# Rescheduling the last batch's routing, the router-weight transpose and the bias additions around the first expert outputs in the expert stage

A Trainium2 kernel in raw Bass, reviewed for correctness before it was run.

## The reference

~~~python
import numpy as np
import jax
import jax.numpy as jnp
def _softmax(x, axis=-1):
    return jax.nn.softmax(x, axis=axis)
def _gelu(x):
    return jax.nn.gelu(x, approximate=True)
def _silu(x):
    return jax.nn.silu(x)
def _sigmoid(x):
    return jax.nn.sigmoid(x)
def _layernorm(x, axis=-1, eps=1e-05):
    m = jnp.mean(x, axis=axis, keepdims=True)
    v = jnp.var(x, axis=axis, keepdims=True)
    return (x - m) / jnp.sqrt(v + eps)
def _scatter_add(tgt, idx, src, axis=0):
    return tgt.at[idx].add(src)
def _segment_sum(src, seg, n):
    return jax.ops.segment_sum(src, seg, n)
kernel_name = 'mk_sandwich_d1_jaxref_r8_bacea6'
def setup_inputs(seed: int=0):
    np.random.seed(seed)
    _w = jnp.asarray
    def _L0_attn_setup():
        import jax, jax.numpy as jnp
        import numpy as np
        B, S, D_MODEL = (2, 256, 128)
        NUM_HEADS, ATTN_DIM = (16, 64)
        key = jax.random.key(seed)
        ks = jax.random.split(key, 9)
        scale = 1.0 / np.sqrt(D_MODEL)
        states = jax.random.normal(ks[0], (B, S, D_MODEL), dtype=jnp.float32)
        Wq = jax.random.normal(ks[1], (D_MODEL, NUM_HEADS * ATTN_DIM), dtype=jnp.float32) * scale
        bq = jnp.zeros((NUM_HEADS * ATTN_DIM,), dtype=jnp.float32)
        Wk = jax.random.normal(ks[2], (D_MODEL, NUM_HEADS * ATTN_DIM), dtype=jnp.float32) * scale
        bk = jnp.zeros((NUM_HEADS * ATTN_DIM,), dtype=jnp.float32)
        Wv = jax.random.normal(ks[3], (D_MODEL, NUM_HEADS * ATTN_DIM), dtype=jnp.float32) * scale
        bv = jnp.zeros((NUM_HEADS * ATTN_DIM,), dtype=jnp.float32)
        Wo = jax.random.normal(ks[4], (NUM_HEADS * ATTN_DIM, D_MODEL), dtype=jnp.float32) * scale
        bo = jnp.zeros((D_MODEL,), dtype=jnp.float32)
        return {'states': states, 'Wq': Wq, 'bq': bq, 'Wk': Wk, 'bk': bk, 'Wv': Wv, 'bv': bv, 'Wo': Wo, 'bo': bo}
    _L0_attn_in = _L0_attn_setup()
    def _L0_ffn_setup():
        import jax, jax.numpy as jnp
        import numpy as np
        import math
        D = 128
        H = 16
        E = 8
        TOPK = 2
        LAT = D // 2
        KPH = LAT // H
        HD = D // H
        def _forward(hs, q_w, q_b, k_w, k_b, v_w, v_b, o_w, o_b, router_w, router_b, w1, b1, w2, b2):
            B, S, _ = hs.shape
            Q = (hs @ q_w + q_b).reshape(B, S, H, HD).transpose(0, 2, 1, 3)
            K = (hs @ k_w + k_b).reshape(B, S, H, KPH).transpose(0, 2, 1, 3)
            V = (hs @ v_w + v_b).reshape(B, S, H, KPH).transpose(0, 2, 1, 3)
            scores = jnp.einsum('bhsk,bhtk->bhst', Q[..., :KPH], K) / math.sqrt(KPH)
            attn = jax.nn.softmax(scores, axis=-1)
            ao = jnp.einsum('bhst,bhtv->bhsv', attn, V)
            ao = ao.transpose(0, 2, 1, 3).reshape(B, S, H * KPH)
            ao = jnp.concatenate([ao, jnp.zeros((B, S, D - LAT), ao.dtype)], axis=-1)
            mla_out = ao @ o_w + o_b
            probs = jax.nn.softmax(mla_out @ router_w + router_b, axis=-1)
            topw, topi = jax.lax.top_k(probs, TOPK)
            topw = topw / (topw.sum(-1, keepdims=True) + 1e-08)
            combine = jnp.sum(jax.nn.one_hot(topi, E, dtype=probs.dtype) * topw[..., None], axis=-2)
            h1 = jnp.einsum('bsd,edf->ebsf', mla_out, w1) + b1[:, None, None, :]
            h1 = jax.nn.gelu(h1, approximate=False)
            h2 = jnp.einsum('ebsf,efd->ebsd', h1, w2) + b2[:, None, None, :]
            moe_out = jnp.einsum('bse,ebsd->bsd', combine, h2)
            return hs + 0.3 * moe_out
        key = jax.random.key(seed)
        ks = jax.random.split(key, 16)
        s = 0.02
        inp = {'hidden_states': jax.random.normal(ks[0], (2, 256, D), jnp.float32), 'q_w': jax.random.normal(ks[1], (D, D), jnp.float32) * s, 'q_b': jnp.zeros((D,), jnp.float32), 'k_w': jax.random.normal(ks[2], (D, LAT), jnp.float32) * s, 'k_b': jnp.zeros((LAT,), jnp.float32), 'v_w': jax.random.normal(ks[3], (D, LAT), jnp.float32) * s, 'v_b': jnp.zeros((LAT,), jnp.float32), 'o_w': jax.random.normal(ks[4], (D, D), jnp.float32) * s, 'o_b': jnp.zeros((D,), jnp.float32), 'router_w': jax.random.normal(ks[5], (D, E), jnp.float32) * s, 'router_b': jnp.zeros((E,), jnp.float32), 'w1': jax.random.normal(ks[6], (E, D, 2 * D), jnp.float32) * s, 'b1': jnp.zeros((E, 2 * D), jnp.float32), 'w2': jax.random.normal(ks[7], (E, 2 * D, D), jnp.float32) * s, 'b2': jnp.zeros((E, D), jnp.float32)}
        return inp
    _L0_ffn_in = _L0_ffn_setup()
    _d = {'L0_attn_states': _L0_attn_in['states'], 'L0_attn_Wq': _L0_attn_in['Wq'], 'L0_attn_bq': _L0_attn_in['bq'], 'L0_attn_Wk': _L0_attn_in['Wk'], 'L0_attn_bk': _L0_attn_in['bk'], 'L0_attn_Wv': _L0_attn_in['Wv'], 'L0_attn_bv': _L0_attn_in['bv'], 'L0_attn_Wo': _L0_attn_in['Wo'], 'L0_attn_bo': _L0_attn_in['bo'], 'L0_ffn_q_w': _L0_ffn_in['q_w'], 'L0_ffn_q_b': _L0_ffn_in['q_b'], 'L0_ffn_k_w': _L0_ffn_in['k_w'], 'L0_ffn_k_b': _L0_ffn_in['k_b'], 'L0_ffn_v_w': _L0_ffn_in['v_w'], 'L0_ffn_v_b': _L0_ffn_in['v_b'], 'L0_ffn_o_w': _L0_ffn_in['o_w'], 'L0_ffn_o_b': _L0_ffn_in['o_b'], 'L0_ffn_router_w': _L0_ffn_in['router_w'], 'L0_ffn_router_b': _L0_ffn_in['router_b'], 'L0_ffn_w1': _L0_ffn_in['w1'], 'L0_ffn_b1': _L0_ffn_in['b1'], 'L0_ffn_w2': _L0_ffn_in['w2'], 'L0_ffn_b2': _L0_ffn_in['b2']}
    _x0 = _d['L0_attn_states']
    _d['L0_attn_states'] = jax.random.normal(jax.random.fold_in(jax.random.key(seed), 1), (4, 1024, 128), dtype=_x0.dtype)
    del _x0
    return _d
def reference(L0_attn_states, L0_attn_Wq, L0_attn_bq, L0_attn_Wk, L0_attn_bk, L0_attn_Wv, L0_attn_bv, L0_attn_Wo, L0_attn_bo, L0_ffn_q_w, L0_ffn_q_b, L0_ffn_k_w, L0_ffn_k_b, L0_ffn_v_w, L0_ffn_v_b, L0_ffn_o_w, L0_ffn_o_b, L0_ffn_router_w, L0_ffn_router_b, L0_ffn_w1, L0_ffn_b1, L0_ffn_w2, L0_ffn_b2):
    def _L0_attn_ref(states, Wq, bq, Wk, bk, Wv, bv, Wo, bo):
        import jax, jax.numpy as jnp
        import numpy as np
        B, S, D_MODEL = (2, 256, 128)
        NUM_HEADS, ATTN_DIM = (16, 64)
        b, s, _ = states.shape
        h, d = (NUM_HEADS, ATTN_DIM)
        def proj(W, bias):
            y = jnp.tanh(states @ W + bias)
            return y.reshape(b, s, h, d).transpose(0, 2, 1, 3)
        q, k, v = (proj(Wq, bq), proj(Wk, bk), proj(Wv, bv))
        alpha = jnp.einsum('bhqd,bhkd->bhqk', q, k) / jnp.sqrt(jnp.float32(d))
        causal = jnp.tril(jnp.ones((s, s), dtype=bool))
        alpha = jnp.where(causal, alpha, jnp.finfo(jnp.float32).min)
        alpha = jax.nn.softmax(alpha, axis=-1)
        ctx = jnp.einsum('bhqk,bhkd->bhqd', alpha, v)
        ctx = ctx.transpose(0, 2, 1, 3).reshape(b, s, h * d)
        return jnp.tanh(ctx @ Wo + bo)
    def _L0_ffn_ref(hidden_states, q_w, q_b, k_w, k_b, v_w, v_b, o_w, o_b, router_w, router_b, w1, b1, w2, b2):
        import jax, jax.numpy as jnp
        import numpy as np
        import math
        D = 128
        H = 16
        E = 8
        TOPK = 2
        LAT = D // 2
        KPH = LAT // H
        HD = D // H
        def _forward(hs, q_w, q_b, k_w, k_b, v_w, v_b, o_w, o_b, router_w, router_b, w1, b1, w2, b2):
            B, S, _ = hs.shape
            Q = (hs @ q_w + q_b).reshape(B, S, H, HD).transpose(0, 2, 1, 3)
            K = (hs @ k_w + k_b).reshape(B, S, H, KPH).transpose(0, 2, 1, 3)
            V = (hs @ v_w + v_b).reshape(B, S, H, KPH).transpose(0, 2, 1, 3)
            scores = jnp.einsum('bhsk,bhtk->bhst', Q[..., :KPH], K) / math.sqrt(KPH)
            attn = jax.nn.softmax(scores, axis=-1)
            ao = jnp.einsum('bhst,bhtv->bhsv', attn, V)
            ao = ao.transpose(0, 2, 1, 3).reshape(B, S, H * KPH)
            ao = jnp.concatenate([ao, jnp.zeros((B, S, D - LAT), ao.dtype)], axis=-1)
            mla_out = ao @ o_w + o_b
            probs = jax.nn.softmax(mla_out @ router_w + router_b, axis=-1)
            topw, topi = jax.lax.top_k(probs, TOPK)
            topw = topw / (topw.sum(-1, keepdims=True) + 1e-08)
            combine = jnp.sum(jax.nn.one_hot(topi, E, dtype=probs.dtype) * topw[..., None], axis=-2)
            h1 = jnp.einsum('bsd,edf->ebsf', mla_out, w1) + b1[:, None, None, :]
            h1 = jax.nn.gelu(h1, approximate=False)
            h2 = jnp.einsum('ebsf,efd->ebsd', h1, w2) + b2[:, None, None, :]
            moe_out = jnp.einsum('bse,ebsd->bsd', combine, h2)
            return hs + 0.3 * moe_out
        return _forward(hidden_states, q_w, q_b, k_w, k_b, v_w, v_b, o_w, o_b, router_w, router_b, w1, b1, w2, b2)
    x = L0_attn_states
    x = x + _layernorm(_L0_attn_ref(_layernorm(x, axis=-1), L0_attn_Wq, L0_attn_bq, L0_attn_Wk, L0_attn_bk, L0_attn_Wv, L0_attn_bv, L0_attn_Wo, L0_attn_bo), axis=-1)
    x = x + _layernorm(_L0_ffn_ref(_layernorm(x, axis=-1), L0_ffn_q_w, L0_ffn_q_b, L0_ffn_k_w, L0_ffn_k_b, L0_ffn_v_w, L0_ffn_v_b, L0_ffn_o_w, L0_ffn_o_b, L0_ffn_router_w, L0_ffn_router_b, L0_ffn_w1, L0_ffn_b1, L0_ffn_w2, L0_ffn_b2), axis=-1)
    return x
_drawn_inputs = setup_inputs
def setup_inputs(seed=0):
    import zlib
    import numpy as np
    out = dict(_drawn_inputs(seed))
    spreads = {'L0_attn_bq': (0.0, 0.364),
     'L0_attn_bk': (0.0, 0.8),
     'L0_attn_bv': (0.0, 0.1),
     'L0_attn_bo': (0.0, 0.1),
     'L0_ffn_q_b': (0.0, 0.8),
     'L0_ffn_k_b': (0.0, 0.8),
     'L0_ffn_v_b': (0.0, 0.8),
     'L0_ffn_o_b': (0.0, 0.8),
     'L0_ffn_router_b': (0.0, 0.8),
     'L0_ffn_b1': (0.0, 0.8),
     'L0_ffn_b2': (0.0, 0.8)}
    factors = {'L0_ffn_q_w': 8.0,
     'L0_ffn_k_w': 8.0,
     'L0_ffn_v_w': 8.0,
     'L0_ffn_o_w': 8.0,
     'L0_ffn_router_w': 8.0,
     'L0_ffn_w1': 8.0,
     'L0_ffn_w2': 8.0}
    for name, (base, spread) in spreads.items():
        noise = np.random.default_rng([zlib.crc32(name.encode()), seed]).standard_normal(out[name].shape)
        drawn = base * np.exp(spread * noise) if base else spread * noise
        out[name] = jnp.asarray(drawn.astype(out[name].dtype))
    for name, factor in factors.items():
        out[name] = (out[name] * factor).astype(out[name].dtype)
    return out
~~~

## The kernel before

This version passed the check below.

Parts that the change does not touch are left out, as marked.

~~~python
from contextlib import ExitStack
import concourse.bass as bass
from concourse import mybir
F32 = mybir.dt.float32
F16 = mybir.dt.float16
BF16 = mybir.dt.bfloat16
U32 = mybir.dt.uint32
ALU = mybir.AluOpType
ACT = mybir.ActivationFunctionType
AX = mybir.AxisListType
P = 128
B, S, D = 4, 1024, 128
T = S // P
NT = B * T
HALF = 512
H1, DH = 16, 64
PAIRS = H1 // 2
N1 = B * PAIRS
WSCALE = 64.0
H2, KD = 16, 4
LAT = H2 * KD
GH = 4
GROUPS = H2 // GH
N2 = B * GROUPS
PARTS = 3
ROWS = 32
TOPROWS = PARTS
PRODUCTS = 6
E, F = 8, 256
FC = F // P
EPS = 1e-5
LOWEST = -3.4e38
CAUSAL = [
# ... lines 34 to 39 left out
WIDTH = [1024, 1024, 1024, 1024, 512]
QSLOT, KSLOT, VSLOT, OSLOT, NSLOT = 0, 2, 4, 6, 8
# ... lines 42 to 56 left out
def build(nc, states, Wq, bq, Wk, bk, Wv, bv, Wo, bo, q_w, q_b, k_w, k_b, v_w, v_b, o_w, o_b,
# ... lines 58 to 60 left out
    q_dram, k_dram = (nc.dram_tensor(f"latent_{name}", (B, GROUPS, ROWS, GH, S), BF16, kind="Internal").ap()
                                for name in ("q", "k"))
    with ExitStack() as ctx:
        def sb(name, shape, dt=F32):
            return ctx.enter_context(nc.sbuf_tensor(name, shape, dt))
        def sem(name):
            return ctx.enter_context(nc.semaphore(name))
# ... lines 68 to 72 left out
        psum = ctx.enter_context(nc.psum_tensor("psum", [P, 8 * HALF], F32))
        def bank(n, count=1):
            return psum[:, n * HALF:(n + count) * HALF]
        X = sb("X", [P, NT, D])
# ... lines 77 to 98 left out
        ARENA, TOP = 38400, 3 * E * F
# ... lines 100 to 111 left out
        ROW_FILLS = 4
# ... lines 113 to 127 left out
        SPREAD = {2: bank(2, 2), 0: bank(4, 2)}
        REST = (slice(16, P), slice(1, 16))
        consts0, consts = sem("consts0"), sem("consts")
        SMALL = 4 + 5 + 2 * KD
# ... lines 132 to 169 left out
        with nc.Block() as block:
            @block.sync
            def _(sp):
# ... lines 173 to 180 left out
                for t, bias in ((2, bv), (0, bq), (1, bk)):
                    sp.dma_start(w_in[0:1, t, :], bias.rearrange("(a n) -> a n", a=1)).then_inc(first_got, 16)
                HD = D // H2
                for dst, src in ((w_lat_in[:, 0:LAT], q_w.rearrange("d (h r) -> d h r", r=HD)[:, :, 0:KD]),
# ... lines 185 to 209 left out
            def _(pool):
                nc.gpsimd.memset(w_first[0:1, 1, :], 0.0).then_inc(first_clear, 1)
                nc.gpsimd.memset(ident[:, :], 0.0).then_inc(consts0, 1)
                pool.wait_ge(consts0, 1)
                nc.gpsimd.affine_select(out=ident[:, :], in_=ident[:, :], compare_op=ALU.not_equal, fill=1.0,
# ... lines 215 to 218 left out
                state_deviation(pool, 0)
                nc.gpsimd.memset(acc[:, T:, 0:1], 1.0).then_inc(consts, 1)
                nc.gpsimd.memset(ones, 1.0).then_inc(consts, 1)
                nc.gpsimd.memset(minus_one[:, :, :], -1.0).then_inc(ones_set, 1)
                nc.gpsimd.memset(zero_rows[0:ROWS, :], 0.0).then_inc(rows_filled, 1)
                nc.gpsimd.memset(minus_rows[0:ROWS, :], -1.0).then_inc(rows_filled, 1)
                nc.gpsimd.tensor_copy(identb[:, :], ident[:, :]).then_inc(consts, 1)
                pool.wait_ge(consts, 6)
            @block.vector
# ... lines 228 to 297 left out
        SC = bank(0, 4).rearrange("p (s c) -> p s c", s=2)
        PJ = bank(4, 2)
        OUT = bank(6, 2)
# ... lines 301 to 313 left out
        PAIR_DMAS = 3
        SUM_LO, SUM_HI = 4, 7
        NORM_FROM = PAIRS + 2
        NORMED = N1 - NORM_FROM
        PEELED = 4
        FILLS_IN = 1
        AHEAD_FROM = N1 - 4
# ... lines 321 to 361 left out
        def first_sync(sp):
# ... lines 363 to 379 left out
            def fill_rows():
                sp.wait_ge(rows_filled, 2)
                for dram, first in ((q_dram, zero_rows), (k_dram, minus_rows)):
                    for rows, src in ((slice(0, TOPROWS), first), (slice(TOPROWS + PRODUCTS * KD, ROWS), zero_rows)):
                        count = (rows.stop - rows.start) * GH
                        sp.dma_start(dram[:, :, rows, :, :].rearrange("b g r j t -> (r j) (b g) t"),
                                     src[0:count, :].unsqueeze(1).to_broadcast([count, N2, S])).then_inc(rows_set, 16)
            def pair(i, par, last=False, norm=False):
                if not at_least_int(i, N1 - 2):
# ... lines 389 to 396 left out
        def first_tensor(pe):
# ... lines 398 to 463 left out
            def denominators(n, par):
# ... lines 465 to 472 left out
                for half in range(2):
# ... lines 474 to 477 left out
                    last.then_inc(den_done, 1)
            def output(n, par):
                if at_least_int(n, N1 - 2):
                    w_now = W_all[:, n % PAIRS, OSLOT:, :]
# ... lines 482 to 572 left out
        def first_scalar(act):
# ... lines 574 to 607 left out
            def pair(i, par, last=False, norm=False):
# ... lines 609 to 622 left out
                if norm:
                    t = i - NORM_FROM
                    wait_apart(act, acc_added, i - 2)
                    nc.scalar.activation(tile, one_tile(acc, t), ACT.Tanh, scale=1.0 / WSCALE).then_inc(tile_tanh, 1)
                exp(i, 2)
                if last:
# ... lines 629 to 640 left out
            def first_queries_keys():
                act.wait_ge(qk_ps, 2)
                nc.scalar.activation(qk, PJ, ACT.Identity, bias=b_lat[:, 0:1]).then_inc(qk_ready, 2)
                act.wait_ge(qk_ready, 2)
                first_part(0)
# ... lines 646 to 652 left out
            def take_states(b):
                states_hi(act, b, PJ)
                begin_acc(b)
            nc.scalar.copy(b1T[:, :], bank(7)[:, 0:E * FC]).then_inc(a0s, 1)
            nc.scalar.copy(b_lat[:, :], bank(7)[:, E * FC:E * FC + 1]).then_inc(a0s, 1)
            begin_acc(0)
            for t in range(2):
                half = slice(t * LAT, (t + 1) * LAT)
                nc.scalar.copy(w_lat[:, half].rearrange("p (g d j) -> p g d j", g=GROUPS, d=KD),
                               w_lat_in[:, half].rearrange("p (g j d) -> p g d j", g=GROUPS, d=KD)).then_inc(a0s, 1)
            value_tanh(0, 0)
            tanh(0, 0, 0)
# ... lines 665 to 673 left out
        def first_gpsimd(pool):
# ... lines 675 to 684 left out
            def inverse_deviation(t):
# ... lines 686 to 688 left out
                nc.gpsimd.tensor_tensor(tile_rstd, tile_rstd, mhalf[:, 0:1], ALU.pow).then_inc(tile_pow, 1)
                nc.gpsimd.tensor_copy(one_tile(acc, t), ob_b[:, :]).then_inc(tile_reset, 1)
            def split_wo():
                pool.wait_ge(wo_got, 16)
# ... lines 693 to 711 left out
        def first_vector(dve):
# ... lines 713 to 726 left out
            def read_denominators(n):
                for half in range(2):
                    dve.wait_ge(den_done, 2 * n + half + 1)
                    now = slice(half * HALF, (half + 1) * HALF)
                    nc.vector.transpose(denT[:, now], PJ[:, now]).then_inc(den_read, 1)
# ... lines 732 to 758 left out
            def hi_first(i, par):
                dve.wait_ge(exp_done, 5 * i + 2)
                p = probs[1]
                nc.vector.tensor_tensor(sums[par][:, :, HALF:], p[:, :, 0:HALF], p[:, :, HALF:], ALU.add).then_inc(sum_hi, 1)
            def hi_second(i, par, half):
                if half == 0:
                    dve.wait_ge(exp_done, 5 * i + 3)
                dve.wait_ge(sum_hi, SUM_HI * i + 1 + half)
                v = sums[par][:, :, HALF:]
                nc.vector.tensor_tensor(v, v, probs[2][:, :, half * HALF:(half + 1) * HALF], ALU.add).then_inc(sum_hi, 1)
            def hi_third(i, par, m):
                if m == 0:
# ... lines 771 to 904 left out
        LEFT = NT - NORMED
# ... lines 906 to 913 left out
        STORES = 2 * PARTS
# ... lines 915 to 927 left out
        SLOT = [bank(0, 2), bank(2, 2), bank(4, 2)]
        AHEAD = [bank(0, 2), bank(2, 2), bank(6, 2)]
        OT, SPARE = bank(6), bank(7)
        ITEMS = 32
        LEAD = 22
        LEFT_AT, LEFT_NORM_AT = 2, 18
        MOMENTS_AT, LATER_MOMENTS_AT, ALL_MOMENTS_AT = 14, 8, 16
        LAST_MOMENTS_AT = 22
        TOPS_AT, OUTPUTS_AT = (28, 12), (20, 4)
        COPIED_AT = (17, 1)
        AO_AT, PROJECT_AT, LAST_PROJECT_AT = (6, 22), 14, 27
        HS_AT, QK_AT, LV_AT = (6, 14), (22, 6), 14
# ... lines 940 to 962 left out
        def maxima_ahead(pe, first, end):
            for m in range(first, end):
# ... lines 965 to 971 left out
                elif m >= 3 and m % 2 == 1:
                    pe.wait_ge(gap_ready, (m - 3) // 2 + 1)
                elif m >= 3:
                    pe.wait_ge(top_done, tops_by(0, m - 3))
                dst = AHEAD[m % 3]
# ... lines 977 to 982 left out
        def keep_busy(pe, count, dst=PJ):
            for _ in range(count):
                nc.tensor.matmul(dst[:, 0:P], ident[:, :], ident[:, :], start=True, stop=True, skip_group_check=True)
        def differences_ahead(act, first, end):
            for k in range(first, end):
# ... lines 988 to 1016 left out
        SPLITS_AT = {8: (0, (0, 1)), 9: (0, (2,)), 12: (1, (0, 1)), 13: (1, (2,))}
        BEGINS = {1: 1, 3: 2, 7: 3}
        ENDS = {2: 1, 6: 2, 10: 3}
        def piece(u, at):
            return u - at if at <= u < at + GH else None
        TC = P // E
        EARLY = B - 1
# ... lines 1024 to 1029 left out
        w1_e = [a4a.take(F, F16).rearrange("p (h f) -> p h f", h=2) for _ in range(2)]
        w2_e = [a4a.take(FC * D, F16).rearrange("p (h c d) -> p h c d", h=2, c=FC) for _ in range(2)]
        cw = a4a.take(E * NT).rearrange("p (e t) -> p e t", e=E)
        c_tok = a4a.take(NT * E).rearrange("p (t e) -> p t e", t=NT)
# ... lines 1034 to 1036 left out
        picked = a4a.take(NT * E).rearrange("p (t e) -> p t e", t=NT)
        b2_diag = a4a.take(TC * D).rearrange("p (t d) -> p t d", t=TC)
        a4b = Arena(a2.at, xT_end - 2 * S)
        mT_b = [*(a4b.take(S) for _ in range(EARLY)), a4.take(S)]
        cT = Arena(xT_end - S, xT_end).take(2 * P)
        a4g, a4v, a4p = Arena(probs_end, probs_end + 2 * S), Arena(qk_end - 2 * S, qk_end), Arena(xT_end, xT_end + 4 * S)
        act_f32 = [[at.take(S) for _ in range(FC)] for at in (a4g, a4p)]
        act_hi = [[at.take(S // 2, F16) for _ in range(FC)] for at in (a4v, a4p)]
        act_lo = [[at.take(S // 2, F16) for _ in range(FC)] for at in (a4v, a4p)]
        HP = [bank(0, 2), bank(2, 2)]
        YP = [bank(4, 2), bank(6, 2)]
        TURNED = YP[0]
        LOGITS, LAST_LOGITS = [bank(n)[:, 0:GH * E] for n in (4, 5)], SPARE[:, 0:T * E]
        READY_AT, READY_STEP = 12, 6
        mT_ps, mT_ready, mhi_ready, mlo_ready = sem("mT_ps"), sem("mT_ready"), sem("mhi_ready"), sem("mlo_ready")
        lg_ps, lg_ready, exp4, cen4, d4, cw_ready = (sem("lg_ps"), sem("lg_ready"), sem("exp4"), sem("cen4"), sem("d4"),
                                                     sem("cw_ready"))
        w1_ready = [sem(f"w1_ready{m}") for m in range(2)]
        w2_ready = [sem(f"w2_ready{m}") for m in range(2)]
        h_done, gelu_done, y_done, y_added = sem("h_done"), sem("gelu_done"), sem("y_done"), sem("y_added")
        act_split = sem("act_split")
        diag_clear, cT_ps, cT_ready, b2_done, b2_added = (sem("diag_clear"), sem("cT_ps"), sem("cT_ready"), sem("b2_done"),
                                                          sem("b2_added"))
        stats5, pow5, rstd5, normed5, out_ready = (sem("stats5"), sem("pow5"), sem("rstd5"), sem("normed5"),
                                                   sem("out_ready"))
        dve_normed5, b2_in, stored = sem("dve_normed5"), sem("b2_in"), sem("stored")
        last_out_ready = sem("last_out_ready")
        N4 = E * B
        LOWS_SHARED = 3
        BIASES_AT = 2
        HT = T // 2
        def low(eng, ops, b):
            eng.wait_ge(mhi_ready, 2 * b + 2)
            upto(eng, mlo_ready, b)
            ops.tensor_tensor(mT[:, 1, b * S:(b + 1) * S], mT_b[b], mT[:, 0, b * S:(b + 1) * S], ALU.subtract
                              ).then_inc(mlo_ready, 1)
        def low_act(eng, ops, n, slot, halves=range(FC)):
            for c in halves:
                if c == 0 and isinstance(n, int) and 0 < n <= LOWS_SHARED:
                    eng.wait_ge(act_split, FC * n)
                eng.wait_ge(gelu_done, FC * n + c + 1)
                ops.tensor_tensor(act_lo[slot][c], act_f32[slot][c], act_hi[slot][c], ALU.subtract).then_inc(act_split, 1)
        def over_e(col):
# ... lines 1080 to 1082 left out
        FIRST_TILES, LAST_TILES = slice(0, EARLY * T), slice(EARLY * T, NT)
# ... lines 1084 to 1086 left out
            sp.dma_start(w1_e[par], w1_parts[:, bass.ds(e, 1), :, :].rearrange("p a h f -> p (a h) f")
                         ).then_inc(w1_ready[par], 16)
            sp.dma_start(w2_e[par].rearrange("p h c d -> p h (c d)"),
                         w2_parts[:, bass.ds(e, 1), :, :].rearrange("p a h f -> p (a h) f")).then_inc(w2_ready[par], 16)
        def exponentials(act, k):
            act.wait_ge(cen4, k + 1)
            v = logits[:, tiles_of(k), :]
            nc.scalar.activation(v, v, ACT.Exp).then_inc(exp4, 1)
        def one_step(dve, steps, ins):
            steps.done(ins)
            steps.now()
        def take_turned(dve, b, h):
            src = TURNED[:, h * HALF:(h + 1) * HALF]
            dve.wait_ge(mT_ps, 2 * b + h + 1)
            nc.vector.tensor_copy(mT_b[b][:, h * HALF:(h + 1) * HALF], src).then_inc(mT_ready, 1)
            nc.vector.tensor_copy(half_batch(mT[:, 0, :], b, h), src).then_inc(mhi_ready, 1)
        def take_half_logits(dve, b, h):
            dve.wait_ge(lg_ps, 2 * b + h + 1)
            at = b * T + GH * h
            nc.vector.tensor_tensor(logits[:, at:at + GH, :], LOGITS[h].rearrange("p (t e) -> p t e", t=GH),
                                    wide(rb_b[:, :], GH), ALU.add).then_inc(lg_ready, 1)
        def centred(dve, steps, k):
            now = tiles_of(k)
            dve.wait_ge(lg_ready, 2 * EARLY + k)
            one_step(dve, steps, nc.vector.tensor_reduce(row_top[:, now], logits[:, now, :], AX.X, ALU.max))
            nc.vector.tensor_tensor(logits[:, now, :], logits[:, now, :], over_e(row_top[:, now]), ALU.subtract
# ... lines 1113 to 1132 left out
                sp.wait_ge(out_ready, b + 1)
                store_out(b * T, T)
            sp.wait_ge(last_out_ready, 1)
            store_out((B - 2) * T, T)
            sp.wait_ge(last_out_ready, 2)
            store_out((B - 1) * T + HT, HT)
            sp.wait_ge(last_out_ready, 3)
            store_out((B - 1) * T, HT)
            sp.wait_ge(stored, 16 * (B + 1))
        def third_tensor(pe, turn_last_outputs, turn_last_ao, project_last):
            def turn_last():
                pe.wait_ge(proj_added, 2 * B)
                pe.wait_ge(lg_ready, 2 * EARLY)
                for t in range(T):
                    last = nc.tensor.transpose(TURNED[:, t * P:(t + 1) * P], acc[:, EARLY * T + t, :], ident[:, :])
                    if t % GH == GH - 1:
                        last.then_inc(mT_ps, 1)
            def route_last():
                pe.wait_ge(mT_ready, 2 * B)
                for t in range(T):
                    last = nc.tensor.matmul(LAST_LOGITS[:, t * E:(t + 1) * E], mT_b[EARLY][:, t * P:(t + 1) * P],
                                            w_router[:, :], start=True, stop=True, skip_group_check=True)
                last.then_inc(lg_ps, 1)
            def hidden_half(e, par, b, c):
                n = B * e + b
                if isinstance(e, int) and e == 0 and b == 0:
                    pe.wait_ge(e_done, ITEMS * N2)
                elif c == 0 and isinstance(n, int) and n == B:
                    pe.wait_ge(cT_ready, 1)
                else:
                    pe.wait_ge(gelu_done, FC * (n - 1) + c + 1)
                for half in range(2):
                    tok = slice(b * S + half * HALF, b * S + (half + 1) * HALF)
                    passes = ((0, 0), (0, 1), (1, 0))
                    for m, (w, x) in enumerate(passes):
                        last = nc.tensor.matmul(HP[c][:, half * HALF:(half + 1) * HALF],
                                                w1_e[par][:, w, c * P:(c + 1) * P], mT[:, x, tok],
                                                start=(m == 0), stop=(m == 2))
                last.then_inc(h_done, 1)
            def hidden_inputs(e, par, b):
                if b == 0:
                    pe.wait_ge(w1_ready[par], 16 * (e // 2 + 1))
                if isinstance(e, int) and e == 0:
                    pe.wait_ge(mlo_ready, b + 1)
            def hidden(e, par, b):
                hidden_inputs(e, par, b)
                for c in range(FC):
                    hidden_half(e, par, b, c)
            def output(n, par, slot):
                pe.wait_ge(act_split, FC * (n + 1))
                if isinstance(n, int) and n == 0:
                    pe.wait_ge(mT_ready, 2 * B)
                    pe.wait_ge(mhi_ready, 2 * B)
                elif isinstance(n, int) and n == 1:
                    pe.wait_ge(raw_copied, 2 * N2)
                    pe.wait_ge(lg_ready, 2 * EARLY + 1)
                elif isinstance(n, int) and BIASES_AT < n <= BIASES_AT + B:
                    pe.wait_ge(b2_added, n - BIASES_AT)
                else:
                    pe.wait_ge(y_added, n - 1)
                pe.wait_ge(w2_ready[par], 16 * (n // (2 * B) + 1))
                for t in range(T):
                    tok = slice(t * P, (t + 1) * P)
                    for c in range(FC):
                        passes = ((act_hi, 0), (act_hi, 1), (act_lo, 0))
                        for m, (h, w) in enumerate(passes):
                            last = nc.tensor.matmul(YP[slot][:, tok], h[slot][c][:, tok], w2_e[par][:, w, c, :],
                                                    start=(c == 0 and m == 0), stop=(c == FC - 1 and m == 2))
                last.then_inc(y_done, 1)
            def turn_weights():
                pe.wait_ge(cw_ready, 2)
                pe.wait_ge(gelu_done, FC * B - 1)
                for k in range(2):
                    last = nc.tensor.transpose(HP[0][:, k * P:(k + 1) * P],
                                               c_tok[:, k * TC:(k + 1) * TC, :].rearrange("p t e -> p (t e)"), ident[:, :])
                last.then_inc(cT_ps, 1)
            def bias(b):
                pe.wait_ge(y_added, BIASES_AT + b)
                if b == 0:
                    pe.wait_ge(b2_in, 16 * TC)
                    pe.wait_ge(cT_ready, 1)
                k, at = b * T // TC, b * T % TC
                for half in range(2):
                    first = at + half * T // 2
                    last = nc.tensor.matmul(YP[(b + 1) % 2][:, half * HALF:(half + 1) * HALF], cT[:, k * P:(k + 1) * P],
                                            b2_diag[:, first:first + T // 2, :].rearrange("p t d -> p (t d)"),
                                            start=True, stop=True)
                last.then_inc(b2_done, 1)
            def expert(e, par, biases=False):
                for b in range(B):
                    hidden(e, par, b)
                    output(B * e + b - 1, par if b > 0 else 1 - par, (b - 1) % 2)
                    if biases and b < B - 1:
                        bias(b + 1)
            hidden_inputs(0, 0, 0)
            hidden_half(0, 0, 0, 0)
            turn_last_outputs()
            hidden_half(0, 0, 0, 1)
            turn_last_ao()
            hidden_inputs(0, 0, 1)
            hidden_half(0, 0, 1, 0)
            project_last()
            hidden_half(0, 0, 1, 1)
            turn_last()
            hidden_inputs(0, 0, 2)
            hidden_half(0, 0, 2, 0)
            route_last()
            output(0, 0, 0)
            hidden_half(0, 0, 2, 1)
            output(1, 0, 1)
            hidden(0, 0, 3)
            turn_weights()
            output(2, 0, 0)
            bias(0)
            expert(1, 1, biases=True)
            with pe.Fori(1, E // 2) as k:
                for par in range(2):
                    expert(2 * k + par, par)
            pe.wait_ge(gelu_done, FC * (N4 - 1) + 1)
            keep_busy(pe, 8, HP[0])
            output(N4 - 1, 1, 1)
        def third_scalar(act, copy_last_outputs, copy_last_ao):
            def unit_half(e, b, c):
                n = B * e + b
                if c == 0 and (not isinstance(n, int) or n >= 2):
                    act.wait_ge(y_done, n - 1)
                wait_apart(act, h_done, FC * n + c + 1)
                at = FC * e + c
                bias = b1T[:, at:at + 1] if isinstance(e, int) else b1T[:, bass.ds(at, 1)]
                nc.scalar.activation(act_hi[b % 2][c], HP[c], ACT.Gelu, scale=1.0 / WSCALE, bias=bias)
                nc.scalar.activation(act_f32[b % 2][c], HP[c], ACT.Gelu, scale=1.0 / WSCALE, bias=bias).then_inc(gelu_done, 1)
            def unit(e, b):
                for c in range(FC):
                    unit_half(e, b, c)
            def normed(b, tiles):
                act.wait_ge(rstd5, 2 * b + 2)
                for t in range(b * T, b * T + tiles):
                    last = nc.scalar.activation(hs[:, t, :], hs[:, t, :], ACT.Identity, scale=rstd[:, t:t + 1],
                                                bias=shift[:, t:t + 1])
                last.then_inc(normed5, 1)
            copy_last_outputs()
            unit_half(0, 0, 0)
            copy_last_ao()
            unit_half(0, 0, 1)
            unit(0, 1)
            unit(0, 2)
            exponentials(act, 1)
            unit(0, 3)
            act.wait_ge(cT_ps, 1)
            nc.scalar.copy(cT, HP[0][:, 0:2 * P]).then_inc(cT_ready, 1)
            for b in range(B):
                unit(1, b)
            with act.Fori(2, E) as e:
                for b in range(B):
                    unit(e, b)
            for b in range(B - 1):
                normed(b, T)
            normed(B - 1, HT)
        def third_gpsimd(pool):
            low_act(pool, nc.gpsimd, 1, 1)
            low(pool, nc.gpsimd, EARLY)
            low_act(pool, nc.gpsimd, 2, 0)
            def residual(b):
                pool.wait_ge(normed5, b + 1)
                nc.gpsimd.tensor_tensor(batch(X, b), batch(X, b), batch(hs, b), ALU.add).then_inc(out_ready, 1)
            for b in range(B):
                now = slice(b * T, (b + 1) * T)
                if b == 1:
                    pool.wait_ge(act_split, FC * (N4 - 1))
                    low_act(pool, nc.gpsimd, N4 - 1, 1, (0,))
                pool.wait_ge(stats5, b + 1)
# ... lines 1304 to 1312 left out
        def third_vector(dve, normalise, add_projected, tops):
            steps = tops
            step, softmax, find_largest = (lambda ins: one_step(dve, tops, ins)), (lambda k: soften(dve, tops, k)), (lambda k: largest(dve, tops, k))
            take_inputs, centre = (lambda b, h: take_turned(dve, b, h)), (lambda k: centred(dve, tops, k))
            def finish_weights(k):
                now = FIRST_TILES if k == 0 else LAST_TILES
                lg, top, tok, idx, pick = logits[:, now, :], sorted8[:, now, :], c_tok[:, now, :], index_f[:, now, :], picked[:, now, :]
# ... lines 1320 to 1335 left out
            def take_last_logits():
                dve.wait_ge(lg_ps, 2 * EARLY + 1)
                nc.vector.tensor_tensor(batch(logits, EARLY), LAST_LOGITS.rearrange("p (t e) -> p t e", t=T),
                                        wide(rb_b[:, :]), ALU.add).then_inc(lg_ready, 1)
            def add(e, b):
                n = B * e + b
                dve.wait_ge(y_done, n + 1)
                if isinstance(e, int) and e == 1:
                    dve.wait_ge(b2_added, b + 1)
                elif not isinstance(n, int) or n >= B:
                    dve.wait_ge(y_added, n - B + 1)
                for t in range(b * T, (b + 1) * T):
                    c = cw[:, e, t:t + 1] if isinstance(e, int) else cw[:, bass.ds(e, 1), t]
                    last = nc.vector.scalar_tensor_tensor(hs[:, t, :], YP[b % 2][:, (t % T) * P:(t % T + 1) * P], c,
                                                          hs[:, t, :], ALU.mult, ALU.add)
                last.then_inc(y_added, 1)
            def add_bias(b):
                dve.wait_ge(b2_done, b + 1)
                dve.wait_ge(y_added, b + 1)
                v = batch(hs, b)
                nc.vector.tensor_tensor(v, YP[(b + 1) % 2].rearrange("p (t d) -> p t d", t=T), v, ALU.add
                                        ).then_inc(b2_added, 1)
            def finish(b):
                dve.wait_ge(rstd5, 2 * b + 1)
                for t in range(b * T + HT, (b + 1) * T):
                    last = nc.vector.tensor_scalar(hs[:, t, :], hs[:, t, :], mv[:, t, 0:1], rstd[:, t:t + 1],
                                                   ALU.subtract, ALU.mult)
                last.then_inc(dve_normed5, 1)
                for first in (b * T + HT, b * T):
                    now = slice(first, first + HT)
                    if first > b * T:
                        dve.wait_ge(dve_normed5, 1)
                    else:
                        dve.wait_ge(normed5, b + 1)
                    nc.vector.tensor_tensor(X[:, now, :], X[:, now, :], hs[:, now, :], ALU.add).then_inc(last_out_ready, 1)
            def last_residual(b):
                dve.wait_ge(normed5, b + 1)
                nc.vector.tensor_tensor(batch(X, b), batch(X, b), batch(hs, b), ALU.add).then_inc(last_out_ready, 1)
            softmax(0)
            normalise(EARLY, GROUPS - 1, 1)
            find_largest(0)
            add_projected(EARLY, 1)
            low_act(dve, nc.vector, 0, 0)
            for h in range(2):
                take_inputs(EARLY, h)
            finish_weights(0)
            take_last_logits()
            centre(1)
            add(0, 0)
            softmax(1)
            find_largest(1)
            finish_weights(1)
            for e in range(2):
                for b in range(1 if e == 0 else 0, B):
                    if B * e + b >= LOWS_SHARED - 1:
                        low_act(dve, nc.vector, B * e + b + 1, (b + 1) % 2)
                    add(e, b)
                    if BIASES_AT <= B * e + b < BIASES_AT + B:
                        add_bias(B * e + b - BIASES_AT)
            with dve.Fori(2, E - 1) as e:
                for b in range(B):
                    low_act(dve, nc.vector, B * e + b + 1, (b + 1) % 2)
                    add(e, b)
            for b in range(B):
                if b < B - 1:
                    low_act(dve, nc.vector, N4 - B + b + 1, (b + 1) % 2, range(FC) if b < B - 2 else (1,))
                add(E - 1, b)
                dve.wait_ge(y_added, N4 - B + b + 1)
# ... lines 1404 to 1411 left out
        def second_sync(sp):
            RUNS_Q = ((0, 1, 3), (3, 2, 2), (4, 1, 1))
            RUNS_K = ((2, 1, 3), (0, 5, 2), (1, 1, 1))
            def store(b, g, c, dram, run, rows, part):
                first, step, count = run
                at = slice(first, first + step * (count - 1) + 1, step)
                v = dram[b, g:g + 1, TOPROWS:TOPROWS + PRODUCTS * KD, :, :] if isinstance(b, int) else \
                    dram[bass.ds(b, 1), g, TOPROWS:TOPROWS + PRODUCTS * KD, :, :]
                v = v.rearrange("o (p d) j t -> (o d j) p t", d=KD)[:, at, :]
# ... lines 1421 to 1426 left out
            def load(b, gi):
                par = gi % 2
                for dst, src, got in ((q_rows, q_dram, qk_in), (k_rows, k_dram, qk_in)):
                    for j in range(GH):
                        v = src[b, gi:gi + 1, :, j, :] if isinstance(b, int) else src[bass.ds(b, 1), gi, :, j, :]
                        sp.dma_start(dst[par][ROWS * j:ROWS * (j + 1), :], v.rearrange("o r t -> (o r) t")
                                     ).then_inc(got[par], 16)
# ... lines 1434 to 1439 left out
            def group(b, gi, last=False):
# ... lines 1441 to 1456 left out
                if n == 1:
                    load_ow()
                    sp.dma_start(experts_in, w1.rearrange("e d f -> d e f")).then_inc(experts_got, 16)
                if n == N2 - 2:
                    sp.wait_ge(w_split, 6)
                    for e in range(2):
# ... lines 1463 to 1481 left out
        def second_tensor(pe):
# ... lines 1483 to 1533 left out
            def turn_outputs(n, h):
                pe.wait_ge(raw_copied, 2 * n + h + 1)
                for x in range(2):
                    last = nc.tensor.transpose(SPARE[:, x * P:(x + 1) * P], out_heads[h][:, x * P:(x + 1) * P],
# ... lines 1538 to 1628 left out
            def turn_half(k, h, two):
                if two == 0 and k == 0:
                    pe.wait_ge(e_done, ITEMS * (N2 - 1) + ITEMS - LEAD + 1)
                elif two == 0:
                    pe.wait_ge(lg_ready, 2 * (k - 1) + h + 1)
                if two == 0 and h == 0:
                    pe.wait_ge(proj_added, 2 * k + 2)
# ... lines 1636 to 1639 left out
            def route_half(k, h):
                pe.wait_ge(mT_ready, 2 * k + h + 1)
                pe.wait_ge(mhi_ready, 2 * k + h + 1)
                for t in range(GH):
                    last = nc.tensor.matmul(LOGITS[h][:, t * E:(t + 1) * E], mT_b[k][:, (GH * h + t) * P:(GH * h + t + 1) * P],
# ... lines 1645 to 1694 left out
            def turn_last_ao():
                pe.wait_ge(out_scaled, 2 * N2)
                for t in range(GH):
                    turn_ao(1, t)
# ... lines 1699 to 1703 left out
        def second_scalar(act):
# ... lines 1705 to 1724 left out
            def copy_outputs(n, h):
                act.wait_ge(ov_done, ITEMS * n + 16 * (h + 1))
                if at_least(n, 1):
                    act.wait_ge(out_turned, 2 * n - 1 + h)
                nc.scalar.copy(out_heads[h], OT[:, h * HALF // 2:(h + 1) * HALF // 2]).then_inc(raw_copied, 1)
            def take_outputs(n, h):
                act.wait_ge(out_turned, 2 * n + h + 1)
                if at_least(n, 1):
                    act.wait_ge(out_scaled, 2 * n - 1 + h)
                nc.scalar.copy(raw_out[h], SPARE[:, 0:HALF // 2]).then_inc(out_taken, 1)
            def copy_ao(b, h):
                act.wait_ge(ao_turned, 2 * b + h + 1)
                upto(act, proj_done, 2 * b + h)
                nc.scalar.copy(aoT[0:LAT, :], SPARE[0:LAT, :]).then_inc(ao_ready, 1)
            def normalise_left(t):
                act.wait_ge(left_pow, 4)
                nc.scalar.activation(acc[:, NORMED + t, :], acc[:, NORMED + t, :], ACT.Identity,
                                     scale=left_rstd[:, t:t + 1], bias=left_shift[:, t:t + 1]).then_inc(left_normed, 1)
            def group(b, gi, last=False):
                n = number(b, gi)
# ... lines 1745 to 1785 left out
        def second_gpsimd(pool):
# ... lines 1787 to 1888 left out
            def add_left():
                pool.wait_ge(left_normed, LEFT)
                nc.gpsimd.tensor_tensor(X[:, NORMED:, :], X[:, NORMED:, :], acc[:, NORMED:, :], ALU.add).then_inc(left_added, 1)
                pool.wait_ge(left_added, 1)
                nc.gpsimd.tensor_copy(acc[:, NORMED:, :], wide(ob_b[:, :], LEFT)).then_inc(acc_set, 1)
            pool.wait_ge(scores_done, 5 * N1)
            nc.gpsimd.memset(half_tops.rearrange("p k t j -> p (k t j)"), LOWEST).then_inc(tops_clear, 1)
# ... lines 1896 to 1910 left out
        def second_vector(dve):
# ... lines 1912 to 1921 left out
            def lower_queries(n, par, h):
                dve.wait_ge(topT_done, 2 * n + h + 1)
                v = q_rows[par][:, h * HALF:(h + 1) * HALF]
                nc.vector.tensor_tensor(v, SPARE.bitcast(BF16)[:, 0:HALF], v, ALU.add).then_inc(tops_ready, 1)
            def normalise(b, gi, h):
                k = 2 * number(b, gi) + h + 1
# ... lines 1928 to 1934 left out
            def add_projected(b, h):
# ... lines 1936 to 1938 left out
                v = batch_tiles(acc, b, GH * h, GH)
                nc.vector.tensor_tensor(v, SPARE.rearrange("p (t c) -> p t c", t=GH), v, ALU.add).then_inc(proj_added, 1)
            def latent_values(b):
                dve.wait_ge(lv_ps, b + 1)
# ... lines 1943 to 2045 left out
_INS = ["L0_attn_states", "L0_attn_Wq", "L0_attn_bq", "L0_attn_Wk", "L0_attn_bk", "L0_attn_Wv", "L0_attn_bv",
# ... lines 2047 to 2049 left out
def kernel(**inputs):
# ... lines 2051 to 2055 left out
    for name in _INS:
        a = np.ascontiguousarray(inputs[name])
        arrays[f"in_{name}"] = a
        args.append(nc.dram_tensor(f"in_{name}", a.shape, mybir.dt.from_np(a.dtype), kind="ExternalInput").ap())
    out = nc.dram_tensor("out_x", (B, S, D), F32, kind="ExternalOutput").ap()
# ... lines 2061 to 2064 left out
~~~

## The change

The change shortens the chain of waits at the start of the expert stage. The last batch's transposed inputs and logits move from `YP[0]` and `SPARE` into `YP[1]`, so `output(0, 0, 0)` can fill `YP[0]` before `route_last()` and no longer waits for that batch to be turned. The softmax and top-k of the last batch, the transpose of the weights into `cT` and the four bias products all move later. `BIASES_AT` becomes 3, and the semaphore counts and PSUM slots are shifted to match.

~~~diff
--- before.py
+++ after.py
@@ -1045,9 +1045,9 @@
         act_lo = [[at.take(S // 2, F16) for _ in range(FC)] for at in (a4v, a4p)]
         HP = [bank(0, 2), bank(2, 2)]
         YP = [bank(4, 2), bank(6, 2)]
         TURNED = YP[0]
-        LOGITS, LAST_LOGITS = [bank(n)[:, 0:GH * E] for n in (4, 5)], SPARE[:, 0:T * E]
+        LOGITS, LAST_LOGITS = [bank(n)[:, 0:GH * E] for n in (4, 5)], YP[1][:, 0:T * E]
         READY_AT, READY_STEP = 12, 6
         mT_ps, mT_ready, mhi_ready, mlo_ready = sem("mT_ps"), sem("mT_ready"), sem("mhi_ready"), sem("mlo_ready")
         lg_ps, lg_ready, exp4, cen4, d4, cw_ready = (sem("lg_ps"), sem("lg_ready"), sem("exp4"), sem("cen4"), sem("d4"),
                                                      sem("cw_ready"))
@@ -1062,9 +1062,9 @@
         dve_normed5, b2_in, stored = sem("dve_normed5"), sem("b2_in"), sem("stored")
         last_out_ready = sem("last_out_ready")
         N4 = E * B
         LOWS_SHARED = 3
-        BIASES_AT = 2
+        BIASES_AT = 3
         HT = T // 2
         def low(eng, ops, b):
             eng.wait_ge(mhi_ready, 2 * b + 2)
             upto(eng, mlo_ready, b)
@@ -1095,9 +1095,9 @@
         def one_step(dve, steps, ins):
             steps.done(ins)
             steps.now()
         def take_turned(dve, b, h):
-            src = TURNED[:, h * HALF:(h + 1) * HALF]
+            src = (TURNED if b < EARLY else YP[1])[:, h * HALF:(h + 1) * HALF]
             dve.wait_ge(mT_ps, 2 * b + h + 1)
             nc.vector.tensor_copy(mT_b[b][:, h * HALF:(h + 1) * HALF], src).then_inc(mT_ready, 1)
             nc.vector.tensor_copy(half_batch(mT[:, 0, :], b, h), src).then_inc(mhi_ready, 1)
         def take_half_logits(dve, b, h):
@@ -1141,24 +1141,25 @@
             sp.wait_ge(stored, 16 * (B + 1))
         def third_tensor(pe, turn_last_outputs, turn_last_ao, project_last):
             def turn_last():
                 pe.wait_ge(proj_added, 2 * B)
-                pe.wait_ge(lg_ready, 2 * EARLY)
+                pe.wait_ge(raw_copied, 2 * N2)
                 for t in range(T):
-                    last = nc.tensor.transpose(TURNED[:, t * P:(t + 1) * P], acc[:, EARLY * T + t, :], ident[:, :])
+                    last = nc.tensor.transpose(YP[1][:, t * P:(t + 1) * P], acc[:, EARLY * T + t, :], ident[:, :])
                     if t % GH == GH - 1:
                         last.then_inc(mT_ps, 1)
             def route_last():
                 pe.wait_ge(mT_ready, 2 * B)
+                pe.wait_ge(mhi_ready, 2 * B)
                 for t in range(T):
                     last = nc.tensor.matmul(LAST_LOGITS[:, t * E:(t + 1) * E], mT_b[EARLY][:, t * P:(t + 1) * P],
                                             w_router[:, :], start=True, stop=True, skip_group_check=True)
                 last.then_inc(lg_ps, 1)
             def hidden_half(e, par, b, c):
                 n = B * e + b
                 if isinstance(e, int) and e == 0 and b == 0:
                     pe.wait_ge(e_done, ITEMS * N2)
-                elif c == 0 and isinstance(n, int) and n == B:
+                elif c == 0 and isinstance(n, int) and n == B + 1:
                     pe.wait_ge(cT_ready, 1)
                 else:
                     pe.wait_ge(gelu_done, FC * (n - 1) + c + 1)
                 for half in range(2):
@@ -1180,12 +1181,10 @@
                     hidden_half(e, par, b, c)
             def output(n, par, slot):
                 pe.wait_ge(act_split, FC * (n + 1))
                 if isinstance(n, int) and n == 0:
-                    pe.wait_ge(mT_ready, 2 * B)
-                    pe.wait_ge(mhi_ready, 2 * B)
+                    pe.wait_ge(lg_ready, 2 * EARLY)
                 elif isinstance(n, int) and n == 1:
-                    pe.wait_ge(raw_copied, 2 * N2)
                     pe.wait_ge(lg_ready, 2 * EARLY + 1)
                 elif isinstance(n, int) and BIASES_AT < n <= BIASES_AT + B:
                     pe.wait_ge(b2_added, n - BIASES_AT)
                 else:
@@ -1200,9 +1199,9 @@
                                                     start=(c == 0 and m == 0), stop=(c == FC - 1 and m == 2))
                 last.then_inc(y_done, 1)
             def turn_weights():
                 pe.wait_ge(cw_ready, 2)
-                pe.wait_ge(gelu_done, FC * B - 1)
+                pe.wait_ge(gelu_done, FC * B + 1)
                 for k in range(2):
                     last = nc.tensor.transpose(HP[0][:, k * P:(k + 1) * P],
                                                c_tok[:, k * TC:(k + 1) * TC, :].rearrange("p t e -> p (t e)"), ident[:, :])
                 last.then_inc(cT_ps, 1)
@@ -1213,18 +1212,20 @@
                     pe.wait_ge(cT_ready, 1)
                 k, at = b * T // TC, b * T % TC
                 for half in range(2):
                     first = at + half * T // 2
-                    last = nc.tensor.matmul(YP[(b + 1) % 2][:, half * HALF:(half + 1) * HALF], cT[:, k * P:(k + 1) * P],
+                    last = nc.tensor.matmul(YP[(BIASES_AT + b + 1) % 2][:, half * HALF:(half + 1) * HALF], cT[:, k * P:(k + 1) * P],
                                             b2_diag[:, first:first + T // 2, :].rearrange("p t d -> p (t d)"),
                                             start=True, stop=True)
                 last.then_inc(b2_done, 1)
             def expert(e, par, biases=False):
                 for b in range(B):
                     hidden(e, par, b)
+                    if biases and b == 0:
+                        turn_weights()
                     output(B * e + b - 1, par if b > 0 else 1 - par, (b - 1) % 2)
-                    if biases and b < B - 1:
-                        bias(b + 1)
+                    if biases:
+                        bias(b)
             hidden_inputs(0, 0, 0)
             hidden_half(0, 0, 0, 0)
             turn_last_outputs()
             hidden_half(0, 0, 0, 1)
@@ -1235,16 +1236,14 @@
             hidden_half(0, 0, 1, 1)
             turn_last()
             hidden_inputs(0, 0, 2)
             hidden_half(0, 0, 2, 0)
+            output(0, 0, 0)
             route_last()
-            output(0, 0, 0)
             hidden_half(0, 0, 2, 1)
             output(1, 0, 1)
             hidden(0, 0, 3)
-            turn_weights()
             output(2, 0, 0)
-            bias(0)
             expert(1, 1, biases=True)
             with pe.Fori(1, E // 2) as k:
                 for par in range(2):
                     expert(2 * k + par, par)
@@ -1275,13 +1274,14 @@
             copy_last_ao()
             unit_half(0, 0, 1)
             unit(0, 1)
             unit(0, 2)
+            unit(0, 3)
             exponentials(act, 1)
-            unit(0, 3)
+            unit(1, 0)
             act.wait_ge(cT_ps, 1)
             nc.scalar.copy(cT, HP[0][:, 0:2 * P]).then_inc(cT_ready, 1)
-            for b in range(B):
+            for b in range(1, B):
                 unit(1, b)
             with act.Fori(2, E) as e:
                 for b in range(B):
                     unit(e, b)
@@ -1352,9 +1352,9 @@
             def add_bias(b):
                 dve.wait_ge(b2_done, b + 1)
                 dve.wait_ge(y_added, b + 1)
                 v = batch(hs, b)
-                nc.vector.tensor_tensor(v, YP[(b + 1) % 2].rearrange("p (t d) -> p t d", t=T), v, ALU.add
+                nc.vector.tensor_tensor(v, YP[(BIASES_AT + b + 1) % 2].rearrange("p (t d) -> p t d", t=T), v, ALU.add
                                         ).then_inc(b2_added, 1)
             def finish(b):
                 dve.wait_ge(rstd5, 2 * b + 1)
                 for t in range(b * T + HT, (b + 1) * T):
@@ -1378,16 +1378,17 @@
             low_act(dve, nc.vector, 0, 0)
             for h in range(2):
                 take_inputs(EARLY, h)
             finish_weights(0)
+            add(0, 0)
             take_last_logits()
             centre(1)
-            add(0, 0)
-            softmax(1)
-            find_largest(1)
-            finish_weights(1)
             for e in range(2):
                 for b in range(1 if e == 0 else 0, B):
+                    if e == 0 and b == EARLY:
+                        softmax(1)
+                        find_largest(1)
+                        finish_weights(1)
                     if B * e + b >= LOWS_SHARED - 1:
                         low_act(dve, nc.vector, B * e + b + 1, (b + 1) % 2)
                     add(e, b)
                     if BIASES_AT <= B * e + b < BIASES_AT + B:
~~~

## The check

The check is the build for the chip, then a run in the instruction-level simulator with its race detector on. The run must end, and the outputs must be finite and agree with the reference within bounds. The ways it can end:

A. it passes
B. a data race: two accesses to the same memory (SBUF, PSUM or DRAM) that nothing orders, a PSUM bank conflict among them
C. a semaphore race: a wait that different increments can meet, or an increment or clear that is not ordered with a wait and can change what the wait sees
D. deadlock or hang: instructions wait on each other for ever, whether the build finds the cycle, the simulator stops, or the run times out
E. NaN or inf turns up in an output or on the way
F. wrong values: finite, but they differ from the reference by more than the check allows
G. a read of memory that was never written or still holds another tile's data, or an access out of bounds
H. the build refuses the kernel: no space, an operand or instruction that the hardware rules do not allow, or a check of the builder such as low-precision accumulation
I. the chip stops the program with an error

## The review, before the run

Constants: B=4, EARLY=3, FC=2, N2=16, BIASES_AT=3. `YP[0]` is banks 4 and 5, `YP[1]` is banks 6 and 7, and `HP[0]` is banks 0 and 1.

**`YP[1]` in the opening.**
- `turn_last` now writes banks 6 and 7. Bank 6 held `OT`, last read by `copy_outputs`; the new `pe.wait_ge(raw_copied, 2 * N2)` covers all 32 copies.
- Bank 7 held `SPARE`, whose last reader is `add_projected(EARLY, 1)`; `proj_added, 2 * B` covers it.
- `take_turned(EARLY, 0)` reads bank 6 after `mT_ps` 7, while the transposes of tiles 4 to 7 go to bank 7. There is no bank conflict.
- `route_last` overwrites bank 6 after `mT_ready` 8 and the added `mhi_ready` 8, so both DVE copies are finished.
- `output(1)` overwrites it after `lg_ready` 7, which `take_last_logits` raises.

**`YP[0]` in the opening.** `output(0)` waits for `lg_ready` 6, the last `LOGITS` read. The `TURNED` reads of batches 0 to 2 precede it because `route_half` waited on `mT_ready` and `mhi_ready` earlier on PE. The dropped waits concerned batch 3, which no longer uses this slot.

**`HP[0]` and `cT`.** `turn_weights` follows `hidden(1,1,0)` and waits for `gelu_done` FC·B+1 = 9, which is unit n=4, c=0. The next writer is n=5, c=0, guarded by `n == B + 1` and `cT_ready`. ACT copies `cT` after `unit(1, 0)` and before `unit(1, 1)`, in agreement. HP[1] keeps its ordinary `gelu_done` wait.

**Biases.** `bias(b)` writes `YP[(BIASES_AT + b + 1) % 2]`, which is `YP[b % 2]`, after `y_added` 3+b. That is the add of n=2+b, the previous occupant of the slot. `output(4..7)` waits for `b2_added` 1..4. `output(8)` returns to `y_added` 7. DVE runs `add_bias(0..3)` after n=3..6 and reads the same parity. `add(1, b)` finds `b2_added` b+1 already issued.

**Deadlock.**
- DVE's `add(0, 0)` needs `output(0)`, which needs `act_split` 2 and `lg_ready` 6; both come earlier on DVE.
- `route_last` needs only `take_inputs`, also earlier on DVE. `take_last_logits` then feeds `output(1)`.
- `output(2)` needs `act_split` 6 from Pool and `y_added` 1.
- `exponentials(1)` follows `unit(0, 3)`, which needs `y_done` 2 and `h_done` 8. DVE reaches `softmax(1)` only after `add(0, 2)`, which needs `y_done` 3. No cycle.
- `turn_weights` needs `cw_ready` 2. `finish_weights(1)` comes before `low_act(4)` and `add(0, 3)` on DVE, so it does not wait on `output(3)`.
- `bias(0)` needs `cT_ready`. ACT reaches that copy because `unit(1, 0)` needs only `y_done` 3 and `h_done` 10.

**Semaphores.** `act_split` is raised by DVE and Pool, but `low_act` for n=1..3 waits for 2, 4 and 6, so ownership stays ordered. `lg_ps` reaches 7 and `mT_ps` reaches 8, as their readers expect.

**Numerics and reads.** The formulas, dtypes and matmul start flags are unchanged. Tile 24..31 weights come from `finish_weights(1)`, which DVE issues before `add(0, 3)`.

**Least trusted place.** `finish_weights(0)` is now followed directly by `add(0, 0)`, which reads `cw[:, 0, t]` on the same engine. `add` waits only for `y_done` 1, and `output(0)` does not depend on `cw_ready`. Before the change, `centre(1)` stood between them, and its `one_step` waited on DVE's own progress.

The Trainium skill's VectorE page says program order does not make a same-engine read after write safe, so the end of `finish_weights` must contain a wait or a step. Its last lines are not shown. The kernel puts explicit same-engine waits almost everywhere, so one is likely there, but no visible line closes this point. If it is absent, the failure is a data race on `cw`.

Chances: A 67%, B 22%, C 2%, D 4%, E 1%, F 2%, G 1%, H 1%, I 0%.

Forecast: A

## The result

The version failed with a data race.

~~~text
PsumBankConflict: PSUM bank conflict (core 0): DVE READ(psum) and the earlier PE WRITE(psum) both use PSUM bank 6, partitions 0-31, and nothing orders them: the earlier instruction is PE instruction #10215 and engine DVE is only synchronized with PE instructions through #10195. Two engines may not access one 2048-byte PSUM bank within the same 32-partition quadrant at the same time, reads included and whether or not their bytes overlap (here partitions 0-127 on PE and 0-127 on DVE): the bank is one single-ported RAM per partition and the hardware does not arbitrate. On trn2 the NEFF runs to completion and NRT reports TRAINIUM_NC_ERROR_TYPE_PSUM_COLLISION (NRT_EXEC_COMPLETED_WITH_ERR, code 1004), a colliding read can return corrupted data and a colliding Activation or DVE write is mostly dropped; measured for every pairing of a PE write, an Activation read or write and a DVE read or write in one block, clean across quadrants and across banks. Order the two with a semaphore wait, or put them on different banks. (neuron-cc's scheduler fences such pairs, in a pass concourse does not run; Tile serializes the accesses to each PSUM bank.)
Prior Instruction I-10386 :  PE Matmult out=[dt.float32@psum_set+3200:[[4096, 128], [1, 128]]] in=[dt.float16@arena_set+1792:[[76800, 128], [1, 128]], dt.float16@arena_set+26880:[[76800, 128], [1, 128]]] start_tensor_calc=False stop_tensor_calc=False tile_size=(128, 128) tile_position=(0, 0) 
Current Instruction I-17698 : DVE TensorTensor wait:S[y_added]>=4 out=[dt.float32@hs_set+3072:[[4096, 128], [1, 1024]]] in=[dt.float32@psum_set+3072:[[4096, 128], [1, 1024]], dt.float32@hs_set+3072:[[4096, 128], [1, 1024]]] op=AluOpType.add  update:S[b2_added]++1
~~~

## The repair

A later version passed the same check. Against the failing version:

~~~diff
--- before.py
+++ after.py
@@ -1238,19 +1238,21 @@
             hidden_inputs(0, 0, 2)
             hidden_half(0, 0, 2, 0)
             output(0, 0, 0)
             route_last()
             hidden_half(0, 0, 2, 1)
             output(1, 0, 1)
             hidden(0, 0, 3)
             output(2, 0, 0)
             expert(1, 1, biases=True)
-            with pe.Fori(1, E // 2) as k:
+            for par in range(2):
+                expert(2 + par, par)
+            with pe.Fori(2, E // 2) as k:
                 for par in range(2):
                     expert(2 * k + par, par)
             pe.wait_ge(gelu_done, FC * (N4 - 1) + 1)
             keep_busy(pe, 8, HP[0])
             output(N4 - 1, 1, 1)
         def third_scalar(act, copy_last_outputs, copy_last_ao):
             def unit_half(e, b, c):
                 n = B * e + b
                 if c == 0 and (not isinstance(n, int) or n >= 2):
~~~

## Why

**The fault.** `output` chooses its wait by a test that holds only for Python integers:

`elif isinstance(n, int) and BIASES_AT < n <= BIASES_AT + B:` followed by `pe.wait_ge(b2_added, n - BIASES_AT)`.

With `BIASES_AT = 3` the range is n = 4..7. `expert(1, 1, biases=True)` calls `output(B * e + b - 1, ...)` with e = 1 and b = 0..3, so it issues n = 3, 4, 5, 6. The call for n = 7 comes at b = 0 of the next expert, which is the first trip of `with pe.Fori(1, E // 2) as k:`. There e is `2 * k + par`, built from a loop register. So n is not an int, and the `else` branch is taken: `pe.wait_ge(y_added, n - 1)`, which is 6 on that trip.

Before the change the range was 3..6. All four of those calls were traced with integers, the last as b = 3 of `expert(1, 1)`.

**The race.** `bias(3)` waits for `y_added` 6 and writes `YP[(3 + 3 + 1) % 2]`, which is `YP[1]`, banks 6 and 7. `output(7)` uses slot (0 - 1) % 2 = 1, the same banks. Its waits are:
- `act_split` 16, raised by `low_act(dve, nc.vector, 7, ...)`, which DVE issues before the add of n = 6;
- `y_added` 6, raised by the add of n = 5;
- `w2_ready`.

DVE's order is `low_act` for 7, the add of n = 6, then `add_bias(3)`. None of `output(7)`'s waits covers `add_bias(3)`. While DVE adds n = 6 out of `YP[0]`, PE may finish `bias(3)`, run the next hidden product and overwrite `YP[1]`.

**The message.** The DVE instruction waits for `y_added` 4, increments `b2_added`, writes at `hs_set+3072` (3 · 1024) and reads at `psum_set+3072` (6 · 512). That is `add_bias(3)`. The PE write at `psum_set+3200` is 128 columns further on, tile t = 1, with start and stop both false, as for the middle passes of `output`.

DVE is synchronized through PE #10195. If that is the last matmul of `bias(3)`, which raises `b2_done` to 4, and if the numbering counts only matmuls, then twelve hidden matmuls, six for t = 0 and two for t = 1 reach #10215. This is the second matmul of t = 1. That numbering rule is not shown, but the count fits.

**The repair.** `for par in range(2): expert(2 + par, par)` traces experts 2 and 3 in Python, and the loop now starts at 2. For n = 7, n is an int, the guard applies, and PE waits for `b2_added` 4. That value comes from `add_bias(3)` itself, so the overwrite follows the read.

This is a cure: the bias product is consumed before it is replaced. The other peeled calls, n = 8 to 14, take the same `else` branch and wait for the same values as in the loop. Only the call at expert 2, b = 0 matters. Expert 3 is peeled along with it because a loop trip covers two experts. Nothing else in the repair bears on the fault.

**Not settled.** Whether matmuls of t = 0 also overlapped the read, and how many values would have come out wrong, is not shown. A smaller cure might keep the loop and move `output(7)`'s wait ahead of it, for example `pe.wait_ge(b2_added, B)` after `expert(1, 1, biases=True)`. It is not run.

## On a chip

It can fail there too, whenever the two accesses meet in time; no chip run is shown. The Trainium skill's PSUM page reports that a TensorE write meeting a VectorE read in one bank and quadrant raises a collision error, with mostly wrong data returned to the read. By the code, `output(7)` can also overwrite the bias product before `add_bias(3)` takes it, so the last batch can get expert output sums, partial or complete, in place of its bias when PE runs far enough ahead of DVE.

## The review in hindsight

The review went wrong at "`output(4..7)` waits for `b2_added` 1..4." It took the range from `BIASES_AT < n <= BIASES_AT + B` and ignored the `isinstance(n, int)` in the same condition.

Counting the calls would have shown the gap. `expert(1, 1, biases=True)` issues `output(3)` to `output(6)`, so `output(7)` belongs to the first trip of `with pe.Fori(1, E // 2) as k:`. There n comes from a register, and the `else` branch waits for `y_added` 6 only.

The next step was also within reach. The review had `bias(b)` writing `YP[b % 2]`, so `bias(3)` lies in `YP[1]`, the slot of `output(7)`. DVE places `low_act` for 7 before `add_bias(3)`, so `act_split` 16 gives no protection.

The review instead put least trust in `finish_weights(0)` followed by `add(0, 0)`. The repaired version keeps that order and passes. The only data race it described was at that place, not at this one.

## What to carry to other kernels

When a schedule constant is shifted, list every call that a guard is meant to catch and check that each is still traced with a Python integer. A test such as `isinstance(n, int)` drops silently to the general wait once the call moves into a register loop. Then ask whether the general wait covers the extra user of the PSUM slot, here the bias product, and not only the ordinary one. The first trip after a peeled section is the place to count.
